# Normalised residual block: gated recurrent mixer plus ternary-weight SwiGLU feed-forward

A Trainium2 kernel in raw Bass, and a series of changes to it. Each change is traced through the code, then its result is given.

The kernel normalises two sequences of 512 tokens, transposes them on the tensor engine, and feeds a gated linear recurrence and a ternary feed-forward whose results are added to the input. Many matmul operands are split into a rounded high part and a low remainder held in f32r buffers, with the Scalar, Pool and Vector engines producing the parts. Each engine runs one hand-ordered instruction stream, and counted semaphores such as `conv_lo_set`, `g_set` and `gt_hi_set` order every hand-over between streams. The last 42 hidden units are handled apart: their product `g_t` is copied into rows 0 to 41 of `gt`, its remainder goes into rows 64 to 105, and Pool fills rows 32 to 63 and 96 to 127 beforehand. Four two-bank PSUM slots are reused through the kernel, and the sync queue stores five output pieces at the end.

## The inputs

The reference program's inputs, by name, type and shape:

~~~text
L0_attn_x: float32 [2, 512, 256]
L0_attn_w_y: float32 [256, 256]
L0_attn_b_y: float32 [256]
L0_attn_w_x: float32 [256, 256]
L0_attn_b_x: float32 [256]
L0_attn_conv_w: float32 [4, 256]
L0_attn_conv_b: float32 [256]
L0_attn_a_param: float32 [256]
L0_attn_w_ig: float32 [256, 256]
L0_attn_b_ig: float32 [256]
L0_attn_w_ag: float32 [256, 256]
L0_attn_b_ag: float32 [256]
L0_attn_w_out: float32 [256, 256]
L0_attn_b_out: float32 [256]
L0_ffn_w1: float32 [682, 256]
L0_ffn_w3: float32 [682, 256]
L0_ffn_w2: float32 [256, 682]
~~~

## The kernel

This version passes the check below.

~~~python
from contextlib import ExitStack
import concourse.bass as bass
from concourse import mybir
P = 128
SEQS, SEQ = 2, 512
TOKENS = SEQS * SEQ
D = 256
HIDDEN = 682
TAPS = 4
KC = D // P
TILES = SEQ // P
FULL = HIDDEN // P
TAIL = HIDDEN - FULL * P
HALF = 64
W3_AT = FULL * P + HALF
W13 = W3_AT + HIDDEN
EPS = 1e-5
WARM = 12
WEIGHTS = D * HIDDEN
B_Y, B_X, CONV_B, A_PARAM, B_IG, B_AG, CONV_W = (KC * i for i in range(7))
PARAMS = CONV_W + KC * TAPS
WX, WY, WIG, WAG, WOUT = range(5)
def build(nc: bass.Bass, x, dense, w13t, w2t, params, b_out, out):
    f32, f32r, bf16 = mybir.dt.float32, mybir.dt.float32r, mybir.dt.bfloat16
    ALU, ACT = mybir.AluOpType, mybir.ActivationFunctionType
    x_dram = x.rearrange("(s t p) d -> s p t d", s=SEQS, p=P)
    out_dram = out.rearrange("(s t p) d -> s p t d", s=SEQS, p=P)
    ctx = ExitStack()
    with ctx:
        def sb(name, shape, dt=f32):
            return ctx.enter_context(nc.sbuf_tensor(name, shape, dt))
        def sem(name):
            return ctx.enter_context(nc.semaphore(name))
        x_sb = sb("x_sb", [P, SEQS, TILES, D])
        xn_y = sb("xn_y", [P, SEQS * TILES * D])
        xn = xn_y[:, :].rearrange("p (s t d) -> p s t d", s=SEQS, t=TILES)
        y = xn_y[:, :].rearrange("p (s c n) -> p s c n", s=SEQS, c=KC)
        xt_hi = sb("xt_hi", [P, SEQS, KC, SEQ], f32r)
        xt_lo = sb("xt_lo", [P, SEQS, KC, SEQ], f32r)
        w_raw = sb("w_raw", [P, 5, KC, D])
        w_hi = sb("w_hi", [P, 5, KC, D], f32r)
        w_lo = sb("w_lo", [P, 5, KC, D], f32r)
        w13_raw = sb("w13_raw", [P, KC, W13])
        w13_q = sb("w13_q", [P, KC, W13], f32r)
        below = sb("below", [P, KC, W13], bf16)
        w2_raw = sb("w2_raw", [P, FULL + 1, D])
        w2_q = sb("w2_q", [P, FULL + 1, D], f32r)
        mult = sb("mult", [P, SEQS, KC, SEQ])
        conv = sb("conv", [P, SEQS, KC, SEQ])
        conv_hi = sb("conv_hi", [P, SEQS, KC, SEQ], f32r)
        conv_lo = sb("conv_lo", [P, SEQS, KC, SEQ], f32r)
        tx = sb("tx", [P, SEQS, KC, SEQ])
        ta = sb("ta", [P, SEQS, KC, SEQ])
        g_hi = sb("g_hi", [P, FULL, SEQS, SEQ], f32r)
        g_lo = sb("g_lo", [P, FULL, SEQS, SEQ], f32r)
        gt = sb("gt", [P, SEQS, SEQ], f32r)
        gt_hi = sb("gt_hi", [P, SEQS, SEQ], f32r)
        RING = 3
        par = sb("par", [P, PARAMS])
        half_b = sb("half_b", [P, 2 * KC])
        a_rate = sb("a_rate", [P, KC])
        sp_e = sb("sp_e", [P, 3, KC])
        b_row = sb("b_row", [1, D])
        b_split = sb("b_split", [1, 2, D], f32r)
        ident = sb("ident", [P, P])
        ones = sb("ones", [P, P])
        stats = sb("stats", [P, SEQS, TILES, 6])
        mv = sb("mv", [P, SEQS, TILES, 2])
        v_eps = sb("v_eps", [P, SEQS, TILES])
        power = sb("power", [P, TILES])
        rstd = sb("rstd", [P, SEQS, TILES])
        b_tap = sb("b_tap", [P, TAPS, KC])
        conv_c = sb("conv_c", [P, TAPS, KC])
        gelu_in = sb("gelu_in", [P, 2])
        abs_sum = sb("abs_sum", [P, 4])
        thr = sb("thr", [P, 2, 2])
        scale = sb("scale", [P, 3])
        thr2 = sb("thr2", [P, 2])
        quarter = sb("quarter", [P, 1])
        s32 = sb("s32", [P, 1])
        w_flat = w_raw[:, :, :, :].rearrange("p m c n -> p (m c n)")
        silu = w_flat[:, 0:RING * SEQ].rearrange("p (r n) -> p r n", r=RING)
        silu_t = below[:, :, :].rearrange("p c n -> p (c n)").bitcast(f32)[:, 0:TOKENS]
        w13_flat = w13_raw[:, :, :].rearrange("p c n -> p (c n)")
        g = w13_flat[:, 0:RING * SEQ].rearrange("p (r n) -> p r n", r=RING)
        g_t = w13_flat[:, RING * SEQ:RING * SEQ + TOKENS]
        slot = [ctx.enter_context(nc.psum_tensor(f"slot{i}", [P, 2, SEQ], f32)) for i in range(4)]
        T_SLOT, X_SLOT, Y_SLOT = (0, 1), (2, 0), (3, 1)
        GX_SLOT, GA_SLOT = (2, 3), (0, 1)
        H_SLOT = ((2, 0, 1, 2, 0), (1, 2, 0, 1, 2))
        TAIL_SLOT = 3
        O_TILES = ((range(0, 2), range(2, 4)), (range(0, 2), range(2, 3), range(3, 4)))
        O_BANK = ((slot[3][:, 0], slot[3][:, 1]), (slot[0][:, 0], slot[0][:, 1], slot[1][:, 0]))
        O_ALL = [(s, i) for s in range(SEQS) for i in range(len(O_TILES[s]))]
        sums13 = slot[3][:, 0, 0:2]
        sum2 = slot[2][:, 0, 0:2]
        WARM_SLOT = 3
        halves = (slice(0, SEQ // 2), slice(SEQ // 2, SEQ))
        def xt_bank(s, h):
            return slot[T_SLOT[s]][:, h].rearrange("p (c n) -> p c n", c=KC)
        x_loaded = [sem(f"x_loaded{i}") for i in range(TILES + 2)]
        w_loaded = [sem(f"w_loaded{m}") for m in range(5)]
        w1_loaded, w3_loaded = sem("w1_loaded"), sem("w3_loaded")
        w2_loaded = sem("w2_loaded")
        par_loaded, b_out_loaded = sem("par_loaded"), sem("b_out_loaded")
        gt_pads_set = sem("gt_pads_set")
        b_hi_set, b_split_set, b_placed = sem("b_hi_set"), sem("b_split_set"), sem("b_placed")
        out_stored = sem("out_stored")
        ones_set = sem("ones_set")
        consts_set, ident_set = sem("consts_set"), sem("ident_set")
        quarter_set = sem("quarter_set")
        gaps_set = sem("gaps_set")
        stats_set, mv_set, v_set, rstd_set = sem("stats_set"), sem("mv_set"), sem("v_set"), sem("rstd_set")
        power_set = sem("power_set")
        b_tap_set, conv_c_set = sem("b_tap_set"), sem("conv_c_set")
        xn_set, xt_psum, xt_hi_set, xt_lo_set = sem("xn_set"), sem("xt_psum"), sem("xt_hi_set"), sem("xt_lo_set")
        w_hi_set = sem("w_hi_set")
        w_lo_set = sem("w_lo_set")
        sp_abs, sp_exp, sp_log, rate_set, half_b_set = (
            sem("sp_abs"), sem("sp_exp"), sem("sp_log"), sem("rate_set"), sem("half_b_set"))
        abs13_set, abs2_set, sum13_psum, sum2_psum = (
            sem("abs13_set"), sem("abs2_set"), sem("sum13_psum"), sem("sum2_psum"))
        thr_set, scale2_set, s2_ready = sem("thr_set"), sem("scale2_set"), sem("s2_ready")
        below_set, w13_q_set, w2_q_set = sem("below_set"), sem("w13_q_set"), sem("w2_q_set")
        xb_psum = sem("xb_psum")
        tap_set, tap_step, conv_set = sem("tap_set"), sem("tap_step"), sem("conv_set")
        conv_hi_set, conv_lo_set = sem("conv_hi_set"), sem("conv_lo_set")
        y_psum, y_set = sem("y_psum"), sem("y_set")
        gx_psum, ga_psum, tx_set, ta_set = sem("gx_psum"), sem("ga_psum"), sem("tx_set"), sem("ta_set")
        a_set, a2_set, mult_set, mult0_set = sem("a_set"), sem("a2_set"), sem("mult_set"), sem("mult0_set")
        nx_step, nx_set, h_set, hy_set = sem("nx_step"), sem("nx_set"), sem("h_set"), sem("hy_set")
        h_psum, silu_set, g_set, g_hi_set, g_lo_set = (
            sem("h_psum"), sem("silu_set"), sem("g_set"), sem("g_hi_set"), sem("g_lo_set"))
        t_psum, silu_t_set, g_t_set, gt_hi_set, gt_lo_set = (
            sem("t_psum"), sem("silu_t_set"), sem("g_t_set"), sem("gt_hi_set"), sem("gt_lo_set"))
        o_psum, o_set = sem("o_psum"), sem("o_set")
        HJ = [(s, j) for s in range(SEQS) for j in range(FULL)]
        block = ctx.enter_context(nc.Block())
        @block.sync
        def _(sp):
            def square(m):
                sp.dma_start(w_raw[:, m], dense[m].rearrange("(c p) n -> p c n", p=P)).then_inc(w_loaded[m], 16)
            for t in range(TILES):
                sp.dma_start(x_sb[:, 0, t], x_dram[0][:, t]).then_inc(x_loaded[t], 16)
            square(WX)
            for i in range(2):
                t = slice(i * TILES // 2, (i + 1) * TILES // 2)
                sp.dma_start(x_sb[:, 1, t], x_dram[1][:, t]).then_inc(x_loaded[TILES + i], 16)
            square(WY)
            square(WIG)
            square(WAG)
            w13_dram = w13t.rearrange("(c p) n -> p c n", p=P)
            sp.dma_start(w13_raw[:, :, 0:HIDDEN], w13_dram[:, :, 0:HIDDEN]).then_inc(w1_loaded, 16)
            sp.dma_start(w13_raw[:, :, W3_AT:W13], w13_dram[:, :, HIDDEN:2 * HIDDEN]).then_inc(w3_loaded, 16)
            sp.dma_start(w2_raw[:, 0:FULL], w2t[0:FULL * P].rearrange("(j p) n -> p j n", p=P)).then_inc(w2_loaded, 16)
            sp.wait_ge(gaps_set, 2)
            sp.dma_start(w2_raw[0:TAIL, FULL], w2t[FULL * P:HIDDEN]).then_inc(w2_loaded, 16)
            sp.dma_start(w2_raw[HALF:HALF + TAIL, FULL], w2t[FULL * P:HIDDEN]).then_inc(w2_loaded, 16)
            square(WOUT)
            sp.dma_start(b_row[:, :], b_out.rearrange("(o d) -> o d", o=1)).then_inc(b_out_loaded, 16)
            sp.wait_ge(w2_q_set, 1)
            sp.wait_ge(b_split_set, 1)
            for k in range(2):
                sp.dma_start(w2_q[TAIL + k:TAIL + k + 1, FULL].bitcast(f32), b_split[:, k].bitcast(f32)).then_inc(b_placed, 16)
            for n, (s, i) in enumerate(O_ALL):
                sp.wait_ge(o_set, n + 1)
                t = slice(O_TILES[s][i].start, O_TILES[s][i].stop)
                sp.dma_start(out_dram[s][:, t], x_sb[:, s, t]).then_inc(out_stored, 16)
            sp.wait_ge(out_stored, 16 * len(O_ALL))
        @block.gpsimd
        def _(pool):
            nc.gpsimd.memset(ones[:, :], 1.0).then_inc(ones_set, 1)
            nc.gpsimd.memset(ident[:, :], 0.0).then_inc(consts_set, 1)
            nc.gpsimd.memset(w13_raw[:, :, HIDDEN:W3_AT], 0.0).then_inc(gaps_set, 1)
            nc.gpsimd.memset(w2_raw[:, FULL, :], 0.0).then_inc(gaps_set, 1)
            pool.wait_ge(consts_set, 1)
            nc.gpsimd.affine_select(out=ident[:, :], in_=ident[:, :], compare_op=ALU.not_equal, fill=1.0, base=0,
                                    pattern=[[-1, P]], channel_multiplier=1).then_inc(ident_set, 1)
            nc.gpsimd.memset(power[:, :], -0.5).then_inc(power_set, 1)
            nc.gpsimd.memset(abs_sum[:, 3:4], 0.0).then_inc(consts_set, 1)
            def square_hi(m):
                pool.wait_ge(w_loaded[m], 16)
                nc.gpsimd.tensor_copy(w_hi[:, m], w_raw[:, m]).then_inc(w_hi_set, 1)
            def square_lo(m, chunks=range(KC)):
                pool.wait_ge(w_hi_set, m + 1)
                c = slice(chunks.start, chunks.stop)
                nc.gpsimd.tensor_tensor(w_lo[:, m, c], w_raw[:, m, c], w_hi[:, m, c].bitcast(f32), ALU.subtract).then_inc(w_lo_set, len(chunks))
            def rates():
                pool.wait_ge(sp_log, 1)
                nc.gpsimd.tensor_scalar(sp_e[:, 0], par[:, A_PARAM:A_PARAM + KC], 0.0, None, ALU.max).then_inc(rate_set, 1)
                pool.wait_ge(rate_set, 1)
                nc.gpsimd.tensor_tensor(sp_e[:, 1], sp_e[:, 0], sp_e[:, 2], ALU.add).then_inc(rate_set, 1)
                pool.wait_ge(rate_set, 2)
                nc.gpsimd.tensor_scalar(a_rate[:, :], sp_e[:, 1], -4.0, None, ALU.mult).then_inc(rate_set, 1)
            def rstd_of(s, tiles, ready):
                pool.wait_ge(mv_set, TILES * s + tiles.stop)
                nc.gpsimd.tensor_scalar(v_eps[:, s, tiles], mv[:, s, tiles, 1], EPS, None, ALU.add).then_inc(v_set, 1)
                pool.wait_ge(v_set, ready)
                pool.wait_ge(power_set, 1)
                nc.gpsimd.tensor_tensor(rstd[:, s, tiles], v_eps[:, s, tiles], power[:, tiles], ALU.pow).then_inc(rstd_set, 1)
            def tap_biases():
                pool.wait_ge(par_loaded, 16)
                for k in range(TAPS):
                    nc.gpsimd.tensor_tensor(b_tap[:, k], par[:, CONV_W + KC * k:CONV_W + KC * (k + 1)], par[:, B_X:B_X + KC], ALU.mult).then_inc(b_tap_set, 1)
            def tap_sum(i):
                pool.wait_ge(b_tap_set, TAPS)
                if i:
                    pool.wait_ge(conv_c_set, i)
                sum_so_far = conv_c[:, i - 1] if i else par[:, CONV_B:CONV_B + KC]
                nc.gpsimd.tensor_tensor(conv_c[:, i], sum_so_far, b_tap[:, TAPS - 1 - i], ALU.add).then_inc(conv_c_set, 1)
            def half_biases():
                nc.gpsimd.tensor_scalar(half_b[:, :], par[:, B_IG:B_IG + 2 * KC], 0.5, None, ALU.mult).then_inc(half_b_set, 1)
            def gt_pads(rows, value, chunk):
                pool.wait_ge(conv_lo_set, chunk)
                nc.gpsimd.memset(gt[rows].bitcast(f32), value).then_inc(gt_pads_set, 1)
            def lo_of_conv(s, c):
                pool.wait_ge(conv_hi_set, KC * s + c + 1)
                nc.gpsimd.tensor_tensor(conv_lo[:, s, c], conv[:, s, c], conv_hi[:, s, c].bitcast(f32), ALU.subtract).then_inc(conv_lo_set, 1)
            def lo_of_g(n):
                s, j = HJ[n]
                pool.wait_ge(g_hi_set, n + 1)
                nc.gpsimd.tensor_tensor(g_lo[:, j, s], g[:, n % RING], g_hi[:, j, s].bitcast(f32), ALU.subtract).then_inc(g_lo_set, 1)
            tap_biases()
            tap_sum(0)
            rstd_of(0, slice(0, TILES // 2), 1)
            rstd_of(0, slice(TILES // 2, TILES), 2)
            for i in range(1, TAPS):
                tap_sum(i)
            pool.wait_ge(xn_set, TILES)
            square_lo(WX)
            rstd_of(1, slice(0, TILES // 2), 3)
            rstd_of(1, slice(TILES // 2, TILES), 4)
            pool.wait_ge(xn_set, 2 * TILES)
            for c in range(KC):
                square_lo(WY, range(c, c + 1))
            for m in (WIG, WAG):
                square_hi(m)
                square_lo(m)
            lo_of_conv(0, 0)
            half_biases()
            rates()
            lo_of_conv(0, 1)
            gt_pads(slice(32, HALF), 1.0, KC)
            pool.wait_ge(gt_pads_set, 1)
            lo_of_conv(1, 0)
            gt_pads(slice(96, P), 0.0, KC + 1)
            pool.wait_ge(gt_pads_set, 2)
            lo_of_conv(1, 1)
            for n in range(2 * FULL):
                lo_of_g(n)
                if n == FULL - 1:
                    pool.wait_ge(b_hi_set, 1)
                    nc.gpsimd.tensor_tensor(b_split[:, 1], b_row[:, :], b_split[:, 0].bitcast(f32), ALU.subtract).then_inc(b_split_set, 1)
        @block.scalar
        def _(act):
            act.dma_start(par[:, :], params).then_inc(par_loaded, 16)
            def square_hi(m):
                act.wait_ge(w_loaded[m], 16)
                nc.scalar.activation(w_hi[:, m], w_raw[:, m], ACT.Copy).then_inc(w_hi_set, 1)
            def xt_hi_of(s):
                for h in range(2):
                    act.wait_ge(xt_psum, 2 * s + h + 1)
                    nc.scalar.activation(xt_hi[:, s, :, halves[h]], xt_bank(s, h), ACT.Copy).then_inc(xt_hi_set, 1)
            junk_a = tx[:, :, :, :].rearrange("p s c n -> p (s c n)")
            junk_b = ta[:, :, :, :].rearrange("p s c n -> p (s c n)")
            junk_c = g_hi[:, :, :, :].rearrange("p j s n -> p (j s n)")
            def abs_sum_of(src, chunks, junk, col, done):
                parts, n = src.shape[0], src.shape[-1]
                out = junk[0:parts, 0:chunks * n]
                if chunks > 1:
                    out = out.rearrange("p (c n) -> p c n", c=chunks)
                nc.scalar.activation(out, src, ACT.Abs, accum_out=abs_sum[0:parts, col:col + 1]).then_inc(done, 1)
            act.wait_ge(par_loaded, 16)
            a_par = par[:, A_PARAM:A_PARAM + KC]
            nc.scalar.activation(sp_e[:, 0], a_par, ACT.Abs).then_inc(sp_abs, 1)
            act.wait_ge(sp_abs, 1)
            nc.scalar.activation(sp_e[:, 1], sp_e[:, 0], ACT.Exp, scale=-1.0).then_inc(sp_exp, 1)
            act.wait_ge(sp_exp, 1)
            nc.scalar.activation(sp_e[:, 2], sp_e[:, 1], ACT.Ln, bias=1.0).then_inc(sp_log, 1)
            def newest_tap(s):
                act.wait_ge(conv_c_set, TAPS)
                act.wait_ge(xb_psum, s + 1)
                k = TAPS - 1
                for c in range(KC):
                    nc.scalar.activation(conv[:, s, c, k:], slot[X_SLOT[s]][:, c, k:], ACT.Identity,
                                         scale=par[:, CONV_W + KC * k + c:CONV_W + KC * k + c + 1],
                                         bias=conv_c[:, k, c:c + 1]).then_inc(tap_set, 1)
            def gelu_of(s):
                act.wait_ge(y_psum, s + 1)
                for c in range(KC):
                    nc.scalar.activation(y[:, s, c], slot[Y_SLOT[s]][:, c], ACT.Gelu,
                                         bias=par[:, B_Y + c:B_Y + c + 1]).then_inc(y_set, 1)
            def silu_of(n):
                s, j = HJ[n]
                act.wait_ge(h_psum, n + 1)
                if n >= RING:
                    act.wait_ge(g_set, n - RING + 1)
                nc.scalar.activation(silu[:, n % RING], slot[H_SLOT[s][j]][:, 0], ACT.Silu,
                                     scale=scale[:, 0:1]).then_inc(silu_set, 1)
            def g_hi_of(n):
                s, j = HJ[n]
                act.wait_ge(g_set, n + 1)
                nc.scalar.activation(g_hi[:, j, s], g[:, n % RING], ACT.Copy).then_inc(g_hi_set, 1)
            def conv_hi_of(s, c):
                act.wait_ge(conv_set, KC * s + c + 1)
                nc.scalar.activation(conv_hi[:, s, c], conv[:, s, c], ACT.Copy).then_inc(conv_hi_set, 1)
            def gate_x(s):
                act.wait_ge(half_b_set, 1)
                act.wait_ge(gx_psum, s + 1)
                for c in range(KC):
                    nc.scalar.activation(tx[:, s, c], slot[GX_SLOT[s]][:, c], ACT.Tanh,
                                         scale=0.5, bias=half_b[:, c:c + 1]).then_inc(tx_set, 1)
            def gate_a(s):
                act.wait_ge(ga_psum, s + 1)
                for c in range(KC):
                    nc.scalar.activation(ta[:, s, c], slot[GA_SLOT[s]][:, c], ACT.Tanh,
                                         scale=0.5, bias=half_b[:, KC + c:KC + c + 1]).then_inc(ta_set, 1)
            def decays(s):
                act.wait_ge(rate_set, 3)
                for c in range(KC):
                    act.wait_ge(ta_set, KC * s + c + 1)
                    nc.scalar.activation(ta[:, s, c], ta[:, s, c], ACT.Exp, scale=a_rate[:, c:c + 1],
                                         bias=a_rate[:, c:c + 1]).then_inc(a_set, 1)
            def mult_of(s, c):
                act.wait_ge(quarter_set, 1)
                act.wait_ge(a2_set, s + 1)
                nc.scalar.activation(mult[:, s, c, 1:], mult[:, s, c, 1:], ACT.Sqrt, scale=-0.25, bias=quarter[:, 0:1]).then_inc(mult_set, 1)
            square_hi(WX)
            xt_hi_of(0)
            act.wait_ge(quarter_set, 2)
            nc.scalar.activation(gelu_in[:, 1:2], gelu_in[:, 0:1], ACT.Gelu)
            square_hi(WY)
            newest_tap(0)
            xt_hi_of(1)
            act.wait_ge(w1_loaded, 16)
            abs_sum_of(w13_raw[:, :, 0:HIDDEN], KC, junk_a, 0, abs13_set)
            act.wait_ge(w3_loaded, 16)
            abs_sum_of(w13_raw[:, :, W3_AT:W13], KC, junk_b, 1, abs13_set)
            conv_hi_of(0, 0)
            newest_tap(1)
            conv_hi_of(0, 1)
            gelu_of(0)
            conv_hi_of(1, 0)
            gelu_of(1)
            gate_x(0)
            conv_hi_of(1, 1)
            act.wait_ge(w2_loaded, 48)
            act.wait_ge(consts_set, 2)
            abs_sum_of(w2_raw[:, 0:FULL, :], FULL, junk_c, 2, abs2_set)
            abs_sum_of(w2_raw[0:TAIL, FULL, :], 1, junk_c[:, FULL * D:], 3, abs2_set)
            gate_a(0)
            decays(0)
            gate_x(1)
            gate_a(1)
            decays(1)
            act.wait_ge(w_lo_set, KC * (WIG + 1))
            silu_of(0)
            silu_of(1)
            g_hi_of(0)
            act.wait_ge(t_psum, 1)
            act.wait_ge(w2_q_set, 1)
            nc.scalar.activation(silu_t[HALF:HALF + TAIL], slot[TAIL_SLOT][0:TAIL].rearrange("p s n -> p (s n)"), ACT.Silu,
                                 scale=scale[0:TAIL, 0:1]).then_inc(silu_t_set, 1)
            g_hi_of(1)
            silu_of(2)
            silu_of(3)
            g_hi_of(2)
            silu_of(4)
            g_hi_of(3)
            g_hi_of(4)
            act.wait_ge(b_out_loaded, 16)
            nc.scalar.activation(b_split[:, 0], b_row[:, :], ACT.Copy).then_inc(b_hi_set, 1)
            for n in range(FULL, 2 * FULL):
                silu_of(n)
                if n > FULL:
                    g_hi_of(n - 1)
            g_hi_of(2 * FULL - 1)
            for s in range(SEQS):
                for c in range(KC):
                    mult_of(s, c)
        @block.vector
        def _(dve):
            nc.vector.memset(quarter[:, :], 0.25).then_inc(quarter_set, 1)
            nc.vector.memset(mult[:, :, :, 0:1], 0.5).then_inc(mult0_set, 1)
            nc.vector.memset(gelu_in[:, 0:1], 0.0).then_inc(quarter_set, 1)
            def statistics(s, tiles):
                for t in tiles:
                    nc.vector.bn_stats(stats[:, s, t], x_sb[:, s, t]).then_inc(stats_set, 1)
            def variance(s, tiles):
                for t in tiles:
                    dve.wait_ge(stats_set, TILES * s + t + 1)
                    nc.vector.bn_aggr(mv[:, s, t], stats[:, s, t]).then_inc(mv_set, 1)
            def normalise(s, tiles, ready):
                dve.wait_ge(rstd_set, ready)
                for t in tiles:
                    nc.vector.tensor_scalar(xn[:, s, t], x_sb[:, s, t], mv[:, s, t, 0:1], rstd[:, s, t:t + 1],
                                            ALU.subtract, ALU.mult).then_inc(xn_set, 1)
            def xt_lo_of(s):
                for h in range(2):
                    dve.wait_ge(xt_hi_set, 2 * s + h + 1)
                    nc.vector.tensor_tensor(xt_lo[:, s, :, halves[h]], xt_bank(s, h), xt_hi[:, s, :, halves[h]].bitcast(f32), ALU.subtract).then_inc(xt_lo_set, 1)
            def threshold_13():
                dve.wait_ge(sum13_psum, 1)
                nc.vector.tensor_scalar(thr[:, 0], sums13, 0.5 / WEIGHTS, None, ALU.mult).then_inc(thr_set, 1)
                nc.vector.tensor_scalar(thr[:, 1], sums13, -0.5 / WEIGHTS, None, ALU.mult).then_inc(thr_set, 1)
                nc.vector.tensor_scalar(scale[:, 0:2], sums13, 1.0 / WEIGHTS, None, ALU.mult).then_inc(thr_set, 1)
            def ternary_13():
                dve.wait_ge(thr_set, 2)
                dve.wait_ge(gaps_set, 1)
                parts = (slice(0, W3_AT), slice(W3_AT, W13))
                for i, cols in enumerate(parts):
                    nc.vector.tensor_scalar(below[:, :, cols], w13_raw[:, :, cols], thr[:, 1, i:i + 1], None, ALU.is_lt).then_inc(below_set, 1)
                for i, cols in enumerate(parts):
                    dve.wait_ge(below_set, i + 1)
                    nc.vector.scalar_tensor_tensor(out=w13_q[:, :, cols], in0=w13_raw[:, :, cols], scalar=thr[:, 0, i:i + 1],
                                                   in1=below[:, :, cols], op0=ALU.is_gt, op1=ALU.subtract).then_inc(w13_q_set, 1)
            def threshold_2():
                dve.wait_ge(sum2_psum, 1)
                nc.vector.tensor_scalar(scale[:, 2:3], sum2[:, 0:1], sum2[:, 1:2], 1.0 / WEIGHTS, ALU.add, ALU.mult).then_inc(s2_ready, 1)
                nc.vector.tensor_scalar(thr2[:, 0:1], sum2[:, 0:1], sum2[:, 1:2], 0.5 / WEIGHTS, ALU.add, ALU.mult).then_inc(s2_ready, 1)
                nc.vector.tensor_scalar(thr2[:, 1:2], sum2[:, 0:1], sum2[:, 1:2], -0.5 / WEIGHTS, ALU.add, ALU.mult).then_inc(s2_ready, 1)
                dve.wait_ge(s2_ready, 1)
                dve.wait_ge(thr_set, 3)
                nc.vector.tensor_tensor(s32[:, :], scale[:, 1:2], scale[:, 2:3], ALU.mult).then_inc(scale2_set, 1)
            def first_columns(s, c):
                dve.wait_ge(conv_c_set, TAPS)
                dve.wait_ge(tap_set, KC * s + c + 1)
                k = TAPS - 1
                nc.vector.scalar_tensor_tensor(
                    out=conv[:, s, c, 0:k], in0=slot[X_SLOT[s]][:, c, 0:k],
                    scalar=par[:, CONV_W + KC * k + c:CONV_W + KC * k + c + 1],
                    in1=conv_c[:, 0:k, c], op0=ALU.mult, op1=ALU.add).then_inc(tap_step, 1)
            def older_taps(s, c):
                step = (TAPS - 1) * (KC * s + c)
                for i in range(1, TAPS):
                    k = TAPS - 1 - i
                    dve.wait_ge(tap_step, step + i)
                    nc.vector.scalar_tensor_tensor(
                        out=conv[:, s, c, i:], in0=slot[X_SLOT[s]][:, c, 0:SEQ - i],
                        scalar=par[:, CONV_W + KC * k + c:CONV_W + KC * k + c + 1],
                        in1=conv[:, s, c, i:], op0=ALU.mult, op1=ALU.add).then_inc(conv_set if i == TAPS - 1 else tap_step, 1)
            def ternary_w2():
                dve.wait_ge(s2_ready, 3)
                dve.wait_ge(w13_q_set, 2)
                b2 = below[:, :, :].rearrange("p c n -> p (c n)")[:, 0:(FULL + 1) * D].rearrange("p (j d) -> p j d", d=D)
                nc.vector.tensor_scalar(b2, w2_raw[:, :, :], thr2[:, 1:2], None, ALU.is_lt).then_inc(below_set, 1)
                dve.wait_ge(below_set, 3)
                nc.vector.scalar_tensor_tensor(out=w2_q[:, :, :], in0=w2_raw[:, :, :], scalar=thr2[:, 0:1], in1=b2,
                                               op0=ALU.is_gt, op1=ALU.subtract).then_inc(w2_q_set, 1)
            def g_of(n):
                s, j = HJ[n]
                if n == 0:
                    dve.wait_ge(scale2_set, 1)
                dve.wait_ge(silu_set, n + 1)
                if n >= RING:
                    dve.wait_ge(g_lo_set, n - RING + 1)
                nc.vector.scalar_tensor_tensor(out=g[:, n % RING], in0=silu[:, n % RING], scalar=s32[:, 0:1],
                                               in1=slot[H_SLOT[s][j]][:, 1], op0=ALU.mult, op1=ALU.mult).then_inc(g_set, 1)
            def gated_input(s):
                dve.wait_ge(tx_set, KC * (s + 1))
                nc.vector.scalar_tensor_tensor(out=tx[:, s], in0=tx[:, s], scalar=1.0, in1=conv[:, s],
                                               op0=ALU.add, op1=ALU.mult).then_inc(nx_step, 1)
            def squares(s):
                dve.wait_ge(a_set, KC * (s + 1))
                nc.vector.tensor_tensor(mult[:, s, :, 1:], ta[:, s, :, 1:], ta[:, s, :, 1:], ALU.mult).then_inc(a2_set, 1)
            def gated_products(s, c):
                dve.wait_ge(mult0_set, 1)
                dve.wait_ge(nx_step, s + 1)
                dve.wait_ge(mult_set, KC * s + c + 1)
                nc.vector.tensor_tensor(tx[:, s, c], tx[:, s, c], mult[:, s, c], ALU.mult).then_inc(nx_set, 1)
            def scan(s, c):
                dve.wait_ge(nx_set, KC * s + c + 1)
                nc.vector.tensor_tensor_scan(tx[:, s, c], ta[:, s, c], tx[:, s, c], 0.0, ALU.mult, ALU.add).then_inc(h_set, 1)
            def gated_output(s, c):
                dve.wait_ge(y_set, KC * s + c + 1)
                dve.wait_ge(h_set, KC * s + c + 1)
                nc.vector.tensor_tensor(tx[:, s, c], tx[:, s, c], y[:, s, c], ALU.mult).then_inc(hy_set, 1)
            def output(n):
                s, i = O_ALL[n]
                dve.wait_ge(o_psum, n + 1)
                t = slice(O_TILES[s][i].start, O_TILES[s][i].stop)
                nc.vector.tensor_tensor(x_sb[:, s, t], O_BANK[s][i][:, 0:len(O_TILES[s][i]) * D].rearrange("p (t d) -> p t d", d=D),
                                        x_sb[:, s, t], ALU.add).then_inc(o_set, 1)
            def tail_product():
                dve.wait_ge(silu_t_set, 1)
                nc.vector.scalar_tensor_tensor(out=g_t[HALF:HALF + TAIL], in0=silu_t[HALF:HALF + TAIL], scalar=s32[HALF:HALF + TAIL, 0:1],
                                               in1=slot[TAIL_SLOT][HALF:HALF + TAIL].rearrange("p s n -> p (s n)"),
                                               op0=ALU.mult, op1=ALU.mult).then_inc(g_t_set, 1)
            def tail_hi():
                dve.wait_ge(g_t_set, 1)
                dve.wait_ge(gt_pads_set, 2)
                nc.vector.tensor_copy(gt_hi[HALF:HALF + TAIL].rearrange("p s n -> p (s n)"), g_t[HALF:HALF + TAIL]).then_inc(gt_hi_set, 1)
                nc.vector.tensor_copy(gt[0:TAIL].rearrange("p s n -> p (s n)"), g_t[HALF:HALF + TAIL]).then_inc(gt_hi_set, 1)
            def tail_lo():
                dve.wait_ge(gt_hi_set, 1)
                nc.vector.tensor_tensor(gt[HALF:HALF + TAIL].rearrange("p s n -> p (s n)"), g_t[HALF:HALF + TAIL],
                                        gt_hi[HALF:HALF + TAIL].rearrange("p s n -> p (s n)").bitcast(f32), ALU.subtract).then_inc(gt_lo_set, 1)
            tile_halves = (range(0, TILES // 2), range(TILES // 2, TILES))
            for i in range(2):
                for t in tile_halves[i]:
                    dve.wait_ge(x_loaded[t], 16)
                    statistics(0, [t])
                variance(0, tile_halves[i])
            for i in range(2):
                normalise(0, tile_halves[i], i + 1)
            xt_lo_of(0)
            for i in range(2):
                dve.wait_ge(x_loaded[TILES + i], 16)
                statistics(1, tile_halves[i])
                variance(1, tile_halves[i])
            normalise(1, tile_halves[0], 3)
            first_columns(0, 0)
            normalise(1, tile_halves[1], 4)
            older_taps(0, 0)
            xt_lo_of(1)
            first_columns(0, 1)
            older_taps(0, 1)
            for c in range(KC):
                first_columns(1, c)
                older_taps(1, c)
            threshold_13()
            ternary_13()
            threshold_2()
            gated_input(0)
            ternary_w2()
            squares(0)
            squares(1)
            g_of(0)
            g_of(1)
            gated_input(1)
            tail_product()
            g_of(2)
            g_of(3)
            g_of(4)
            g_of(5)
            tail_hi()
            g_of(6)
            g_of(7)
            tail_lo()
            g_of(8)
            g_of(9)
            for s in range(SEQS):
                for c in range(KC):
                    gated_products(s, c)
                    scan(s, c)
                    gated_output(s, c)
            for n in range(len(O_ALL)):
                output(n)
        @block.tensor
        def _(pe):
            def transposes(s, tiles):
                for t in tiles:
                    pe.wait_ge(xn_set, TILES * s + t + 1)
                    for c in range(KC):
                        mm = nc.tensor.transpose(xt_bank(s, 2 * t // TILES)[:, c, t * P % (SEQ // 2):t * P % (SEQ // 2) + P],
                                                 xn[:, s, t, c * P:(c + 1) * P], ident[:, :])
                    if 2 * (t + 1) % TILES == 0:
                        mm.then_inc(xt_psum, 1)
            def dense_terms(dst, m, terms, first, last, chunk_ready=None, chunks=range(KC)):
                for c in chunks:
                    if chunk_ready:
                        pe.wait_ge(chunk_ready[0], chunk_ready[1] + c)
                    for o in range(KC):
                        for i, (w, v) in enumerate(terms):
                            mm = nc.tensor.matmul(dst[:, o], w[:, m, c, o * P:(o + 1) * P], v[:, c], start=(first and i == 0 and c == 0),
                                                  stop=(last and i == len(terms) - 1 and c == KC - 1))
                return mm
            def dense_product(dst, m, hi, lo, done, hi_ready=None, lo_ready=None, between=None):
                dense_terms(dst, m, [(w_hi, hi), (w_lo, hi)], True, False, hi_ready)
                if between:
                    between()
                dense_terms(dst, m, [(w_hi, lo)], False, True, lo_ready).then_inc(done, 1)
            def hidden(n):
                s, j = HJ[n]
                for o, col in enumerate((j * P, W3_AT + TAIL + j * P)):
                    for c in range(KC):
                        for v in (xt_hi, xt_lo):
                            mm = nc.tensor.matmul(slot[H_SLOT[s][j]][:, o], w13_q[:, c, col:col + P], v[:, s, c],
                                                  start=(c == 0 and v is xt_hi), stop=(c == KC - 1 and v is xt_lo))
                mm.then_inc(h_psum, 1)
            def hidden_tail():
                for s in range(SEQS):
                    for c in range(KC):
                        for v in (xt_hi, xt_lo):
                            mm = nc.tensor.matmul(slot[TAIL_SLOT][:, s], w13_q[:, c, FULL * P:(FULL + 1) * P], v[:, s, c],
                                                  start=(c == 0 and v is xt_hi), stop=(c == KC - 1 and v is xt_lo))
                mm.then_inc(t_psum, 1)
            def out_tile(s, i, t):
                at = (t - O_TILES[s][i].start) * D
                return O_BANK[s][i][:, at:at + D]
            def down(s):
                for j in range(FULL + 1):
                    if j < FULL:
                        pe.wait_ge(g_lo_set, FULL * s + j + 1)
                    else:
                        pe.wait_ge(gt_hi_set, 2)
                        pe.wait_ge(gt_lo_set, 1)
                        pe.wait_ge(b_placed, 32)
                    for i, tiles in enumerate(O_TILES[s]):
                        for t in tiles:
                            rows = slice(t * P, (t + 1) * P)
                            parts = (g_hi[:, j], g_lo[:, j]) if j < FULL else (gt,)
                            for k, v in enumerate(parts):
                                nc.tensor.matmul(out_tile(s, i, t), v[:, s, rows], w2_q[:, j], start=(j == 0 and t == tiles.start and k == 0),
                                                 stop=False, skip_group_check=True)
            def project(s):
                pe.wait_ge(w_loaded[WOUT], 16)
                for c in range(KC):
                    pe.wait_ge(hy_set, KC * s + c + 1)
                    for i, tiles in enumerate(O_TILES[s]):
                        for t in tiles:
                            mm = nc.tensor.matmul(out_tile(s, i, t), tx[:, s, c, t * P:(t + 1) * P], w_raw[:, WOUT, c],
                                                  start=False, stop=(c == KC - 1), skip_group_check=True)
                        if c == KC - 1:
                            mm.then_inc(o_psum, 1)
            def warm(count, cols):
                for _ in range(count):
                    nc.tensor.matmul(slot[WARM_SLOT][:, 0, 0:cols], ones[:, :], ones[:, 0:cols], start=True, stop=True)
            first_half, second_half = range(0, TILES // 2), range(TILES // 2, TILES)
            pe.wait_ge(ones_set, 1)
            warm(WARM, P)
            pe.wait_ge(ident_set, 1)
            transposes(0, first_half)
            warm(1, P // 2)
            transposes(0, second_half)
            def sums_of_w13():
                pe.wait_ge(abs13_set, 2)
                pe.wait_ge(y_set, KC)
                nc.tensor.matmul(sums13, ones[:, :], abs_sum[:, 0:2], start=True, stop=True).then_inc(sum13_psum, 1)
            def sum_of_w2():
                pe.wait_ge(abs2_set, 2)
                pe.wait_ge(tx_set, KC)
                nc.tensor.matmul(sum2, ones[:, :], abs_sum[:, 2:4], start=True, stop=True).then_inc(sum2_psum, 1)
            def first_x_terms(weights, part, ready, h):
                pe.wait_ge(ready, h + 1)
                for c in range(KC):
                    for o in range(KC):
                        for w in weights:
                            mm = nc.tensor.matmul(slot[X_SLOT[0]][:, o, halves[h]], w[:, WX, c, o * P:(o + 1) * P],
                                                  part[:, 0, c, halves[h]],
                                                  start=(part is xt_hi and h == 0 and c == 0 and w is w_hi),
                                                  stop=(part is xt_lo and h == 1 and c == KC - 1), skip_group_check=True)
                return mm
            pe.wait_ge(w_hi_set, WX + 1)
            first_x_terms((w_hi,), xt_hi, xt_hi_set, 0)
            first_x_terms((w_hi,), xt_lo, xt_lo_set, 0)
            first_x_terms((w_hi,), xt_hi, xt_hi_set, 1)
            pe.wait_ge(w_lo_set, KC * (WX + 1))
            for h in range(2):
                first_x_terms((w_lo,), xt_hi, xt_hi_set, h)
            first_x_terms((w_hi,), xt_lo, xt_lo_set, 1).then_inc(xb_psum, 1)
            pe.wait_ge(w_hi_set, WY + 1)
            dense_terms(slot[Y_SLOT[0]], WY, [(w_hi, xt_hi[:, 0]), (w_hi, xt_lo[:, 0])], True, False)
            transposes(1, first_half)
            transposes(1, second_half)
            pe.wait_ge(w_lo_set, KC * WY + 1)
            dense_terms(slot[Y_SLOT[0]], WY, [(w_lo, xt_hi[:, 0])], False, True, chunks=[0])
            pe.wait_ge(w_lo_set, KC * WY + 2)
            dense_terms(slot[Y_SLOT[0]], WY, [(w_lo, xt_hi[:, 0])], False, True, chunks=[1]).then_inc(y_psum, 1)
            pe.wait_ge(xt_hi_set, 4)
            dense_terms(slot[X_SLOT[1]], WX, [(w_hi, xt_hi[:, 1]), (w_lo, xt_hi[:, 1])], True, False)
            pe.wait_ge(xt_lo_set, 4)
            dense_terms(slot[X_SLOT[1]], WX, [(w_hi, xt_lo[:, 1])], False, True).then_inc(xb_psum, 1)
            dense_product(slot[Y_SLOT[1]], WY, xt_hi[:, 1], xt_lo[:, 1], y_psum)
            def gate_bank(s, m, slots, o):
                terms = [(w, v, c) for w, v in ((w_hi, conv_hi), (w_lo, conv_hi), (w_hi, conv_lo)) for c in range(KC)]
                for i, (w, v, c) in enumerate(terms):
                    mm = nc.tensor.matmul(slot[slots[s]][:, o], w[:, m, c, o * P:(o + 1) * P], v[:, s, c],
                                          start=(i == 0), stop=(i == len(terms) - 1))
                return mm
            def gate_product(s, m, slots, done, between=None):
                pe.wait_ge(w_lo_set, KC * (m + 1))
                dense_product(slot[slots[s]], m, conv_hi[:, s], conv_lo[:, s], done,
                              (conv_hi_set, KC * s + 1), (conv_lo_set, KC * s + 1), between)
            pe.wait_ge(conv_set, KC)
            gate_product(0, WIG, GX_SLOT, gx_psum)
            sums_of_w13()
            pe.wait_ge(w_lo_set, KC * (WAG + 1))
            for o in range(KC):
                pe.wait_ge(conv_set, KC + o + 1)
                mm = gate_bank(0, WAG, GA_SLOT, o)
            mm.then_inc(ga_psum, 1)
            pe.wait_ge(thr_set, 3)
            gate_product(1, WIG, GX_SLOT, gx_psum, sum_of_w2)
            pe.wait_ge(y_set, 2 * KC)
            gate_product(1, WAG, GA_SLOT, ga_psum)
            pe.wait_ge(w13_q_set, 2)
            pe.wait_ge(s2_ready, 3)
            hidden(0)
            pe.wait_ge(ta_set, KC)
            hidden(1)
            pe.wait_ge(tx_set, 2 * KC)
            hidden_tail()
            pe.wait_ge(ta_set, 2 * KC)
            hidden(2)
            pe.wait_ge(g_set, 1)
            hidden(3)
            pe.wait_ge(g_set, 2)
            hidden(4)
            pe.wait_ge(g_set, 3)
            hidden(5)
            pe.wait_ge(g_set, 4)
            hidden(6)
            pe.wait_ge(g_set, 5)
            hidden(7)
            pe.wait_ge(g_set, 6)
            hidden(8)
            pe.wait_ge(g_set, 7)
            hidden(9)
            pe.wait_ge(w2_q_set, 1)
            pe.wait_ge(g_t_set, 1)
            down(0)
            pe.wait_ge(g_set, 9)
            down(1)
            for s in range(SEQS):
                project(s)
def kernel(L0_attn_x, L0_attn_w_y, L0_attn_b_y, L0_attn_w_x, L0_attn_b_x, L0_attn_conv_w, L0_attn_conv_b,
           L0_attn_a_param, L0_attn_w_ig, L0_attn_b_ig, L0_attn_w_ag, L0_attn_b_ag, L0_attn_w_out, L0_attn_b_out,
           L0_ffn_w1, L0_ffn_w3, L0_ffn_w2):
    import numpy as np
    import concourse.bacc as bacc
    from concourse.bass_utils import run_bass_kernel_spmd
    x = np.ascontiguousarray(L0_attn_x)
    w3t = np.asarray(L0_ffn_w3).T
    vectors = [L0_attn_b_y, L0_attn_b_x, L0_attn_conv_b, L0_attn_a_param, L0_attn_b_ig, L0_attn_b_ag, *L0_attn_conv_w]
    arrays = {
        "x": x.reshape(TOKENS, D),
        "dense": np.stack([L0_attn_w_x, L0_attn_w_y, L0_attn_w_ig, L0_attn_w_ag, L0_attn_w_out]),
        "w13t": np.concatenate([np.asarray(L0_ffn_w1).T, w3t[:, FULL * P:], w3t[:, :FULL * P]], axis=1),
        "w2t": np.asarray(L0_ffn_w2).T,
        "params": np.stack(vectors).reshape(len(vectors) * KC, P).T,
        "b_out": np.asarray(L0_attn_b_out),
    }
    arrays = {k: np.ascontiguousarray(v) for k, v in arrays.items()}
    nc = bacc.Bacc("TRN2", target_bir_lowering=False, num_devices=1)
    aps = [nc.dram_tensor(k, v.shape, mybir.dt.from_np(v.dtype), kind="ExternalInput").ap() for k, v in arrays.items()]
    out = nc.dram_tensor("out", (TOKENS, D), mybir.dt.float32, kind="ExternalOutput").ap()
    build(nc, *aps, out)
    result = run_bass_kernel_spmd(nc, [arrays], core_ids=[0])
    return result.results[0]["out"].reshape(x.shape)
~~~

## The check

Each version is built for the chip and then run in the instruction-level simulator with its race detector on. The run must end, and the outputs must be finite and agree with the reference within bounds. A version can fail by a data race (a PSUM bank conflict among them), a semaphore race, a deadlock, NaN or inf, wrong values, a read of memory that it has not written, or a refusal by the build. The simulator fills memory that was never written with NaN and refuses most reads of bytes that still belong to an earlier tile.

## Change 1, to the kernel above

~~~diff
--- before.py
+++ after.py
@@ -210,8 +210,7 @@
                 nc.gpsimd.tensor_tensor(conv_c[:, i], sum_so_far, b_tap[:, TAPS - 1 - i], ALU.add).then_inc(conv_c_set, 1)
             def half_biases():
                 nc.gpsimd.tensor_scalar(half_b[:, :], par[:, B_IG:B_IG + 2 * KC], 0.5, None, ALU.mult).then_inc(half_b_set, 1)
-            def gt_pads(rows, value, chunk):
-                pool.wait_ge(conv_lo_set, chunk)
+            def gt_pads(rows, value):
                 nc.gpsimd.memset(gt[rows].bitcast(f32), value).then_inc(gt_pads_set, 1)
             def lo_of_conv(s, c):
                 pool.wait_ge(conv_hi_set, KC * s + c + 1)
@@ -240,11 +239,9 @@
             half_biases()
             rates()
             lo_of_conv(0, 1)
-            gt_pads(slice(32, HALF), 1.0, KC)
-            pool.wait_ge(gt_pads_set, 1)
+            gt_pads(slice(32, HALF), 1.0)
             lo_of_conv(1, 0)
-            gt_pads(slice(96, P), 0.0, KC + 1)
-            pool.wait_ge(gt_pads_set, 2)
+            gt_pads(slice(96, P), 0.0)
             lo_of_conv(1, 1)
             for n in range(2 * FULL):
                 lo_of_g(n)
~~~

The change drops the `chunk` parameter and the `conv_lo_set` wait from `gt_pads`, and removes Pool's two waits on `gt_pads_set` after the memsets. Two things are to be checked: whether the `gt_pads_set` wait in `tail_hi` orders both memsets before every later write to overlapping rows of `gt`, and whether every reader of `conv_lo` is ordered by its own waits on `conv_lo_set`.

`TAIL` is 42, so `tail_hi` writes rows 0 to 41 of `gt` and `tail_lo` rows 64 to 105. They overlap the memsets on rows 32 to 41 and 96 to 105. Each memset adds 1 to `gt_pads_set`, `tail_hi` waits for 2 before its copies, and `tail_lo` waits for `gt_hi_set` behind them. On the tensor queue `gate_product` waits for `conv_lo_set` 1 and 2, later 3 and 4, and `gate_bank` follows the first pair. Both places hold.

In Pool's own stream `lo_of_conv(0, 1)` writes `conv_lo` on 128 partitions, with core 2 on 32 to 47. Next comes the memset of `gt[32:64]`. Core k serves partitions 16k to 16k+15 of every instruction, counted from the instruction's first partition, so core 0 takes 32 to 47. No wait stands between them, and the Trainium skill's GPSIMD page says that a core starts the next instruction once its own share is finished.

Core 0 can therefore write partitions 32 to 47 while core 2 still writes there. The bytes differ, yet such simultaneous writes are a hazard on the chip itself. The three following memset boundaries repeat the fault, later in the queue.

Verdict: it fails with a data race.

Result: the version failed with a data race.

~~~text
RaceCondition: Serialization hazard (Pool instruction with Q7 core 2 writing SBUF partitions 32-47 then Pool instruction with Q7 core 0 writing SBUF partitions 32-47): the earlier instruction is Pool instruction #41 and engine Pool is only synchronized with Pool instructions through #39 when the current instruction issues; two Q7 cores both reading, or both writing, the same 16 SBUF partitions at the same time can corrupt data and hang the Pool engine (seen on trn2 hardware). Make the Pool engine wait for the earlier instruction's completion before it issues the current one.
Earlier instruction:
[cut]
~~~

## Change 2, to the kernel above

~~~diff
--- before.py
+++ after.py
@@ -128,13 +128,21 @@
         y_psum, y_set = sem("y_psum"), sem("y_set")
         gx_psum, ga_psum, tx_set, ta_set = sem("gx_psum"), sem("ga_psum"), sem("tx_set"), sem("ta_set")
         a_set, a2_set, mult_set, mult0_set = sem("a_set"), sem("a2_set"), sem("mult_set"), sem("mult0_set")
-        nx_step, nx_set, h_set, hy_set = sem("nx_step"), sem("nx_set"), sem("h_set"), sem("hy_set")
+        nx_step, nx_set, nx1_set = sem("nx_step"), sem("nx_set"), sem("nx1_set")
+        a_psum, h_set, hy_set = sem("a_psum"), sem("h_set"), sem("hy_set")
         h_psum, silu_set, g_set, g_hi_set, g_lo_set = (
             sem("h_psum"), sem("silu_set"), sem("g_set"), sem("g_hi_set"), sem("g_lo_set"))
         t_psum, silu_t_set, g_t_set, gt_hi_set, gt_lo_set = (
             sem("t_psum"), sem("silu_t_set"), sem("g_t_set"), sem("gt_hi_set"), sem("gt_lo_set"))
+        hy_hi_set, hy_lo_set = sem("hy_hi_set"), sem("hy_lo_set")
         o_psum, o_set = sem("o_psum"), sem("o_set")
+        ON_ACT = 2 * FULL - 2
         HJ = [(s, j) for s in range(SEQS) for j in range(FULL)]
+        def store(queue, n):
+            s, i = O_ALL[n]
+            queue.wait_ge(o_set, n + 1)
+            t = slice(O_TILES[s][i].start, O_TILES[s][i].stop)
+            queue.dma_start(out_dram[s][:, t], x_sb[:, s, t]).then_inc(out_stored, 16)
         block = ctx.enter_context(nc.Block())
         @block.sync
         def _(sp):
@@ -162,10 +170,8 @@
             sp.wait_ge(b_split_set, 1)
             for k in range(2):
                 sp.dma_start(w2_q[TAIL + k:TAIL + k + 1, FULL].bitcast(f32), b_split[:, k].bitcast(f32)).then_inc(b_placed, 16)
-            for n, (s, i) in enumerate(O_ALL):
-                sp.wait_ge(o_set, n + 1)
-                t = slice(O_TILES[s][i].start, O_TILES[s][i].stop)
-                sp.dma_start(out_dram[s][:, t], x_sb[:, s, t]).then_inc(out_stored, 16)
+            for n in (0, 1, 2, 4):
+                store(sp, n)
             sp.wait_ge(out_stored, 16 * len(O_ALL))
         @block.gpsimd
         def _(pool):
@@ -178,6 +184,12 @@
                                     pattern=[[-1, P]], channel_multiplier=1).then_inc(ident_set, 1)
             nc.gpsimd.memset(power[:, :], -0.5).then_inc(power_set, 1)
             nc.gpsimd.memset(abs_sum[:, 3:4], 0.0).then_inc(consts_set, 1)
+            pool.wait_ge(gaps_set, 2)
+            pool.wait_ge(ident_set, 1)
+            pool.wait_ge(power_set, 1)
+            pool.wait_ge(consts_set, 2)
+            nc.gpsimd.memset(gt[32:HALF].bitcast(f32), 1.0).then_inc(gt_pads_set, 1)
+            pool.wait_ge(gt_pads_set, 1)
             def square_hi(m):
                 pool.wait_ge(w_loaded[m], 16)
                 nc.gpsimd.tensor_copy(w_hi[:, m], w_raw[:, m]).then_inc(w_hi_set, 1)
~~~

The change declares new semaphores and `ON_ACT`, moves output stores into a `store` helper that the sync queue calls for four indices, and adds an early Pool memset of `gt[32:HALF]`. Two things are to be checked: whether the issued stores bring `out_stored` to `16 * len(O_ALL)`, and whether `gt_pads_set` reaching 2 in `tail_hi` means every memset of `gt` has finished.

`O_ALL` has 2 + 3 = 5 entries, and the closing line waits for `out_stored` 80. `store` is called for indices 0, 1, 2 and 4, which gives 4 × 16 = 64, so the sync queue would block there. `gt_pads_set` now gets three increments: the early memset, then the two from `gt_pads`. The 2 that `tail_hi` awaits no longer counts the memset of `gt[96:128]`.

The same shift breaks Pool's own waits sooner. The early memset is awaited and leaves the semaphore at 1. `gt_pads(slice(32, HALF), 1.0, KC)` then issues another memset, and the `pool.wait_ge(gt_pads_set, 1)` behind it is already satisfied. `lo_of_conv(1, 0)` waits only for `conv_hi_set` 3, from a Scalar copy that does not depend on the memset.

That memset has core 0 writing partitions 32 to 47. The subtraction into `conv_lo` has core 2 writing the same partitions, and core 2 has no share of the memset to finish first. The two writes are unordered, a data race. It is met before the store shortfall, which lies behind all the outputs.

Verdict: it fails with a data race.

Result: the version failed with a data race.

~~~text
RaceCondition: Serialization hazard (Pool instruction with Q7 core 0 writing SBUF partitions 32-47 then Pool instruction with Q7 core 2 writing SBUF partitions 32-47): the earlier instruction is Pool instruction #43 and engine Pool is only synchronized with Pool instructions through #42 when the current instruction issues; two Q7 cores both reading, or both writing, the same 16 SBUF partitions at the same time can corrupt data and hang the Pool engine (seen on trn2 hardware). Make the Pool engine wait for the earlier instruction's completion before it issues the current one.
Earlier instruction:
I-165 :  PL Memset wait:S[conv_lo_set]>=2 out=[dt.float32@gt_set+32768:[[1024, 32], [1, 1024]]] mode=Const constant=1065353216  update:S[gt_pads_set]++1
Current instruction:
[cut]
~~~

## Change 3, to the kernel above

~~~diff
--- before.py
+++ after.py
@@ -53,6 +53,7 @@
         ta = sb("ta", [P, SEQS, KC, SEQ])
         g_hi = sb("g_hi", [P, FULL, SEQS, SEQ], f32r)
         g_lo = sb("g_lo", [P, FULL, SEQS, SEQ], f32r)
+        hy_hi, hy_lo = conv_hi, conv_lo
         gt = sb("gt", [P, SEQS, SEQ], f32r)
         gt_hi = sb("gt_hi", [P, SEQS, SEQ], f32r)
         RING = 3
@@ -91,6 +92,9 @@
         TAIL_SLOT = 3
         O_TILES = ((range(0, 2), range(2, 4)), (range(0, 2), range(2, 3), range(3, 4)))
         O_BANK = ((slot[3][:, 0], slot[3][:, 1]), (slot[0][:, 0], slot[0][:, 1], slot[1][:, 0]))
+        S_BANK = (slot[1][:, 1], slot[2][:, 0], slot[2][:, 1])
+        def state(s, c):
+            return S_BANK[(KC * s + c) % len(S_BANK)]
         O_ALL = [(s, i) for s in range(SEQS) for i in range(len(O_TILES[s]))]
         sums13 = slot[3][:, 0, 0:2]
         sum2 = slot[2][:, 0, 0:2]
@@ -116,6 +120,8 @@
         xn_set, xt_psum, xt_hi_set, xt_lo_set = sem("xn_set"), sem("xt_psum"), sem("xt_hi_set"), sem("xt_lo_set")
         w_hi_set = sem("w_hi_set")
         w_lo_set = sem("w_lo_set")
+        wout_hi_set, wout_lo_set = sem("wout_hi_set"), sem("wout_lo_set")
+        g_hi_end_set = sem("g_hi_end_set")
         sp_abs, sp_exp, sp_log, rate_set, half_b_set = (
             sem("sp_abs"), sem("sp_exp"), sem("sp_log"), sem("rate_set"), sem("half_b_set"))
         abs13_set, abs2_set, sum13_psum, sum2_psum = (
@@ -301,6 +307,10 @@
                 s, j = HJ[n]
                 act.wait_ge(g_set, n + 1)
                 nc.scalar.activation(g_hi[:, j, s], g[:, n % RING], ACT.Copy).then_inc(g_hi_set, 1)
+            def tail_hi(dst):
+                act.wait_ge(g_t_set, 1)
+                act.wait_ge(gt_pads_set, 2)
+                nc.scalar.activation(dst.rearrange("p s n -> p (s n)"), g_t[HALF:HALF + TAIL], ACT.Copy).then_inc(gt_hi_set, 1)
             def conv_hi_of(s, c):
                 act.wait_ge(conv_set, KC * s + c + 1)
                 nc.scalar.activation(conv_hi[:, s, c], conv[:, s, c], ACT.Copy).then_inc(conv_hi_set, 1)
@@ -365,6 +375,7 @@
             silu_of(2)
             silu_of(3)
             g_hi_of(2)
+            tail_hi(gt_hi[HALF:HALF + TAIL])
             silu_of(4)
             g_hi_of(3)
             g_hi_of(4)
@@ -374,6 +385,8 @@
                 silu_of(n)
                 if n > FULL:
                     g_hi_of(n - 1)
+                if n == FULL + 1:
+                    tail_hi(gt[0:TAIL])
             g_hi_of(2 * FULL - 1)
             for s in range(SEQS):
                 for c in range(KC):
@@ -486,11 +499,6 @@
                 nc.vector.scalar_tensor_tensor(out=g_t[HALF:HALF + TAIL], in0=silu_t[HALF:HALF + TAIL], scalar=s32[HALF:HALF + TAIL, 0:1],
                                                in1=slot[TAIL_SLOT][HALF:HALF + TAIL].rearrange("p s n -> p (s n)"),
                                                op0=ALU.mult, op1=ALU.mult).then_inc(g_t_set, 1)
-            def tail_hi():
-                dve.wait_ge(g_t_set, 1)
-                dve.wait_ge(gt_pads_set, 2)
-                nc.vector.tensor_copy(gt_hi[HALF:HALF + TAIL].rearrange("p s n -> p (s n)"), g_t[HALF:HALF + TAIL]).then_inc(gt_hi_set, 1)
-                nc.vector.tensor_copy(gt[0:TAIL].rearrange("p s n -> p (s n)"), g_t[HALF:HALF + TAIL]).then_inc(gt_hi_set, 1)
             def tail_lo():
                 dve.wait_ge(gt_hi_set, 1)
                 nc.vector.tensor_tensor(gt[HALF:HALF + TAIL].rearrange("p s n -> p (s n)"), g_t[HALF:HALF + TAIL],
@@ -532,12 +540,9 @@
             g_of(2)
             g_of(3)
             g_of(4)
-            g_of(5)
-            tail_hi()
-            g_of(6)
-            g_of(7)
             tail_lo()
-            g_of(8)
+            for n in range(FULL, 2 * FULL - 1):
+                g_of(n)
             g_of(9)
             for s in range(SEQS):
                 for c in range(KC):
~~~

The change moves the two `tail_hi` copies from the Vector to the Scalar engine, runs `tail_lo` before `g_of(5)`, and declares some aliases, a helper and semaphores. Two things are to be checked: whether the `gt_hi_set` wait in `tail_lo` orders it after the writes of `g_t` and the memsets of `gt`, and whether the new Scalar and Vector instruction orders leave every wait satisfiable.

Each `tail_hi` call waits for `g_t_set` 1, set by `tail_product`, and for `gt_pads_set` 2, which takes both memsets. The first call writes `gt_hi` and raises `gt_hi_set` to 1; the second comes later on Scalar, whose queue the Trainium skill calls strict FIFO. So the 1 that `tail_lo` awaits follows `g_t` and both memsets. Scalar writes `gt` rows 0 to 41 and Vector rows 64 to 105, which are disjoint, and `down` waits for `gt_hi_set` 2 and `gt_lo_set` 1.

Scalar reaches its first `tail_hi` after `g_hi_of(2)`. The `tail_product` it needs sits on Vector before `g_of(2)` and needs `silu_t_set`, raised earlier on Scalar. Pool's memsets precede every `lo_of_g`, and the last Scalar step they stand behind is `conv_hi_of(1, 0)`, far in front of `tail_hi`. `tail_lo` follows `g_of(4)`, which needs `silu_of(4)`, itself behind that `tail_hi`, so its wait is met by then.

`g_of(5)` needs `silu_set` 6 and `g_lo_set` 3. `silu_of(5)` needs `g_set` 3, already given, and `lo_of_g(2)` needs `g_hi_of(2)`. The second `tail_hi` repeats waits already met, so no circle forms.

Verdict: it passes the check.

Result: the version passed the check.
